# A change to a kernel

A Trainium2 kernel in raw Bass. Each change is traced through the code before it is run; then its result is given, and at the end why.

## The inputs

From the reference program:

~~~python
kernel_name = 'mk_rec_standalone_d1_rec_r8_b161b8'
~~~

The reference program's inputs, by name, type and shape:

~~~text
r_goby_idx: int32 [2048]
r_is_indel: int32 [2048]
r_matches_ref: int32 [2048]
r_from_seq: int32 [2048, 64]
r_to_seq: int32 [2048, 64]
r_count_fwd: int32 [2048]
r_count_rev: int32 [2048]
r_nwf_numbers: int32 [11, 2048, 32]
r_nwf_freqs: int32 [11, 2048, 32]
L0_rec_goby_emb: float32 [100, 4]
L0_rec_bool_emb: float32 [2, 2]
L0_rec_count_emb: float32 [12500, 5]
L0_rec_base_emb: float32 [85, 6]
L0_rec_seq_Wx: float32 [6, 256]
L0_rec_seq_Wh: float32 [64, 256]
L0_rec_seq_b: float32 [256]
L0_rec_nwf_num_emb: float32 [6, 1000, 4]
L0_rec_nwf_freq_emb: float32 [6, 1000, 4]
L0_rec_nwf_Wx: float32 [6, 8, 32]
L0_rec_nwf_Wh: float32 [6, 8, 32]
L0_rec_nwf_b: float32 [6, 32]
L0_rec_reduce_W: float32 [234, 64]
L0_rec_reduce_b: float32 [64]
~~~

## The kernel

This version passes the check below. Parts that the changes do not touch are left out, as marked.

~~~python
from contextlib import ExitStack
from itertools import zip_longest
import numpy as np
import concourse.bass as bass
from concourse import mybir
F32 = mybir.dt.float32
BF16 = mybir.dt.bfloat16
I32 = mybir.dt.int32
I16 = mybir.dt.int16
U8 = mybir.dt.uint8
ALU = mybir.AluOpType
ACT = mybir.ActivationFunctionType
P = 128
B = 2048
SLOTS = B // P
LANES = P
SEQ_T, NWF_T = 64, 32
TOK_ROWS = 96
SEQ_H, SEQ_E, VOCAB = 64, 6, 85
NWF_H, NWF_E, NWF_ROWS = 8, 8, 1000
FEATURES = 11
COLS = FEATURES * LANES
SETS = [(0, 2), (2, 2), (4, 2), (6, 2), (8, 1), (9, 2)]
NSETS = len(SETS)
# ... lines 25 to 36 stand in the diff
         ((1152, 256, ((5, 0, 256),)), (1024, 128, ((4, 0, 128),)))]
GATES = [(2, ACT.Tanh), (0, ACT.Sigmoid), (1, ACT.Sigmoid), (3, ACT.Sigmoid)]
FORGET = 2
PAIRS = []
for _m, (_f, _n) in enumerate(SETS):
    if _n == 2:
        PAIRS += [[(_ty, _m, (0, 1)), (_ty, _m, (2, 3))] for _ty in range(2)]
    else:
        PAIRS.append([(_ty, _m, (0, 1, 2, 3)) for _ty in range(2)])
NPAIRS = len(PAIRS)
ALL_PAIRS = NPAIRS * NWF_T
SET_LAST = [max(j for j, pair in enumerate(PAIRS) if pair[0][1] == m) for m in range(NSETS)]
SHARE = 2 * FEATURES * B // P
PAIRS_AT = [[] for _ in CELLS]
# ... lines 51 to 65 stand in the diff
    kind, step, k = CELLS[n]
# ... lines 67 to 72 stand in the diff
    _x = [("x", _r, _m) for _r, _m in SETS_AT[_n]]
    if CELLS[_n][0] == "seq":
        USES += [("gate", _n, 0), *_x, ("gate", _n, 1)]
        if later_seq(_n) is not None:
            USES.append(("sx", later_seq(_n)))
        USES.append(("gate", _n, 3))
    else:
        USES += [*_x, ("gate", _n, 0), ("gate", _n, 1), ("gate", _n, 3)]
    if _n == LAST_SEQ + 1:
# ... lines 82 to 96 stand in the diff
            return stack.enter_context(nc.sbuf_tensor(name, shape, dt))
        def sem(name):
            return ctx.enter_context(nc.semaphore(name))
# ... lines 100 to 106 stand in the diff
        seq_out_w = sb("seq_out_w", [P, OUT], F32)
        nwf_w = sb("nwf_w", [P, 2, NSETS, 4, 64], F32)
# ... lines 109 to 115 stand in the diff
        def gather_small(pool, places):
            for n, s in places:
                table = (goby_emb, bool_emb, bool_emb, count_emb, count_emb)[n]
                at, width = ((0, 4), (4, 2), (6, 2), (8, 5), (13, 5))[n]
                nc.gpsimd.indirect_dma_start(
# ... lines 121 to 128 stand in the diff
        seq_c = sb("seq_c", [P, 2, 2 * CH], F32)
        nwf_c = [sb(f"nwf_c{k}", [P, p[1] + q[1]], F32) for k, (p, q) in enumerate(PARTS)]
        nwf_x = sb("nwf_x", [P, 2, COLS], F32)
        seq_x = sb("seq_x", [P, X_RING, 2, CH], BF16)
        tok = sb("tok", [TOK_ROWS, 2, 4 * CH], BF16)
        seq_hot = sb("seq_hot", [TOK_ROWS, 2, 4 * CH], BF16)
        low = sb("low", [P, LOW_RING, 2, 4 * CH], BF16)
        high = sb("high", [P, HIGH_RING, 2, CH], U8)
        hot = sb("hot", [P, HOT_RING, 4, 2, CH], BF16)
        kept = sb("kept", [P, KEPT_RING, 2, CH], F32)
        gates = {g: sb(f"gate{g}", [P, 2, 2 * CH], F32) for g in (0, 1, 3)}
        ig = sb("ig", [P, 2 * CH], F32)
        tanh_c = sb("tanh_c", [P, 2 * CH], F32)
        raw = sb("raw", [P, 2, SHARE], I32)
        near = sb("near", [P, SHARE], I16)
        wrap = sb("wrap", [P, SHARE], I16)
        low_of = sb("low_of", [P, 2, SHARE], BF16)
        high_of = sb("high_of", [P, 2, SHARE], U8)
        W = SEQ_T * 2 * B // P
        tok_raw = gates[0][:, :, :].rearrange("p a c -> p (a c)").bitcast(I32)
        tok_near = gates[1][:, 0, :].bitcast(I16)
        tok_wrap = gates[1][:, 1, :].bitcast(I16)
        tok_of = gates[3][:, 0, :].bitcast(BF16)
        spare = kept[:, :, :, :].rearrange("p a b c -> p (a b c)")
        NT, XB = 2 * NSETS + 1, 4 * SEQ_H
        room = [0]
        def part_of(words):
            room[0] += words
            return spare[:, room[0] - words:room[0]]
        def by_table(flat):
            return flat.rearrange("p (n d) -> p n d", n=NT)
        tab_f, tab_r = by_table(part_of(NT * 32)), by_table(part_of(NT * 32))
# ... lines 161 to 173 stand in the diff
        s_few = sem("s_few")
        s_tokens = sem("s_tokens")
        s_cst = sem("s_cst")
        s_tables = sem("s_tables")
        s_x_w = sem("s_x_w")
        s_h_w = sem("s_h_w")
        s_rows = sem("s_rows")
        s_bias = sem("s_bias")
        s_late = sem("s_late")
        s_chain = sem("s_chain")
        s_few_idx = sem("s_few_idx")
        s_small_set = sem("s_small_set")
        tokens_made = sem("tokens_made")
        tokens_stored = sem("tokens_stored")
# ... lines 188 to 194 left out
        ab_done = sem("ab_done")
        f_ready = sem("f_ready")
        f_done = sem("f_done")
        low_here = [sem(f"low_here{n}") for n in range(LOW_RING)]
        high_here = [sem(f"high_here{n}") for n in range(HIGH_RING)]
        hot_ready = sem("hot_ready")
        looked_up = sem("looked_up")
        kept_ready = sem("kept_ready")
        ig_ready = sem("ig_ready")
        c_scaled = sem("c_scaled")
        c_ready = sem("c_ready")
        tanh_ready = sem("tanh_ready")
        h_ready = sem("h_ready")
# ... lines 208 to 215 stand in the diff
        def widths(n):
            kind, _, k = CELLS[n]
            return (CH, CH) if kind == "seq" else (PARTS[k][0][1], PARTS[k][1][1])
        def flat(bank):
            return bank[:, :, :].rearrange("p b c -> p (b c)")
        def in_sbuf(n):
            return slice(0, sum(widths(n)))
        def in_psum(n):
            wp, wq = widths(n)
            return slice(CH - wp, CH + wq)
        def h_of(n):
            kind, _, k = CELLS[n]
            return seq_h[:, k, :, :].rearrange("p b c -> p (b c)") if kind == "seq" else nwf_h[k][:, :]
        def c_of(n):
            kind, _, k = CELLS[n]
            return seq_c[:, k, :] if kind == "seq" else nwf_c[k][:, :]
        def begin_use(pe, what):
            at_least(pe, ab_done, USE[what] - 1)
            return ab[USE[what] % 2]
        def ab_is_done(eng, what):
            at_least(eng, ab_done, USE[what] + 1)
# ... lines 237 to 241 left out
        def in_range(dve, near, wrap, src, rows, to=None):
            link(dve, nc.vector.tensor_scalar(near, src, float(-rows), float(rows - 1), ALU.max, ALU.min))
            link(dve, nc.vector.tensor_scalar(wrap, near, 0.0, float(rows), ALU.is_lt, ALU.mult))
            return nc.vector.tensor_tensor(near if to is None else to, near, wrap, ALU.add)
        def make_few(dve):
# ... lines 247 to 253 stand in the diff
        def load_raw(sp, r):
            at_least(sp, digits_made, r - 1)
            sp.dma_start(raw[:, r % 2, :], indices[:, r, :]).then_inc(raw_here[r % 2], 16)
        def make_digits(dve, r):
            dve.wait_ge(raw_here[r % 2], 16 * (r // 2 + 1))
            link(dve, in_range(dve, near[:, :], wrap[:, :], raw[:, r % 2, :], NWF_ROWS))
            at_least(dve, digits_stored[r % 2], 32 * (r // 2))
            nc.vector.tensor_scalar(low_of[:, r % 2, :].bitcast(I16), near[:, :], 127, LOW_BITS,
                                    ALU.bitwise_and, ALU.bitwise_or)
            link(dve, nc.vector.tensor_scalar(wrap[:, :], near[:, :], 7, 7, ALU.logical_shift_right, ALU.bitwise_and))
            nc.vector.tensor_copy(high_of[:, r % 2, :], wrap[:, :]).then_inc(digits_made, 1)
        def store_digits(sp, r):
            sp.wait_ge(digits_made, r + 1)
            for to, of in ((low_dram, low_of), (high_dram, high_of)):
                sp.dma_start(to[r, :, :, :, :].rearrange("j g u c -> (j g u c)").rearrange("(p c) -> p c", p=P),
                             of[:, r % 2, :]).then_inc(digits_stored[r % 2], 16)
        def in_parts(dve, parts, left, rest):
            for part in range(3):
                link(dve, nc.vector.tensor_copy(parts(part), left))
                if part < 2:
                    link(dve, nc.vector.tensor_tensor(rest, left, parts(part), ALU.subtract))
                left, rest = rest, left
        def make_x_weights(dve):
            dve.wait_ge(s_cst, 16)
            dve.wait_ge(s_x_w, 16)
# ... lines 279 to 293 left out
        def load_tokens(sp, s):
            step, k = divmod(s, 2)
            at_least(sp, seq_hot_ready, s - 1)
            if s == 0:
                sp.wait_ge(tokens_stored, 16)
            sp.dma_start(tok[:, s % 2, :],
                         tok_dram[step:step + 1, 4 * k:4 * k + 4, :, :, :].rearrange("t h z o l -> t (h z o l)")
                         .to_broadcast([TOK_ROWS, 4 * CH])).then_inc(tok_here[s % 2], 16)
# ... lines 302 to 307 left out
        def seq_lookup(pe, s):
            at_least(pe, seq_hot_ready, s + 1)
            to = begin_use(pe, ("sx", s))
            view = seq_hot[:, s % 2, :].rearrange("p (q h z l) -> p q h z l", q=2, h=2, z=2)
            for q in range(2):
                for z in range(2):
                    for c in range(2):
                        last = nc.tensor.matmul(to[64 * z + 32 * c:64 * z + 32 * c + 32, q, :],
                                                seq_tab[0:TOK_ROWS, 32 * c:32 * c + 32], view[:, q, :, z, :],
                                                start=True, stop=True)
            last.then_inc(ab_ready, 1)
        def seq_store_x(act, s):
            act.wait_ge(ab_ready, USE["sx", s] + 1)
            nc.scalar.copy(seq_x[:, s % X_RING, :, :], ab[USE["sx", s] % 2][:, :, :]).then_inc(ab_done, 1)
        def load_pair(sp, p):
            step, j = divmod(p, NPAIRS)
            if j == 0:
                sp.wait_ge(digits_stored[step % 2], 32 * (step // 2 + 1))
            at_least(sp, hot_ready, p - LOW_RING + 1)
            sp.dma_start(low[:, p % LOW_RING, :, :],
                         low_dram[step:step + 1, j, :, :, :].rearrange("t (h g) u c -> t h (g u c)", h=2)
                         .to_broadcast([P, 2, 4 * CH])).then_inc(low_here[p % LOW_RING], 16)
            at_least(sp, kept_ready, p - HIGH_RING + 1)
            for g in range(4):
                sp.dma_start(high[32 * g:32 * g + 32, p % HIGH_RING, :, :].rearrange("p u c -> p (u c)"),
                             high_dram[step, j, g:g + 1, :, :].rearrange("g u c -> g (u c)")
                             .to_broadcast([32, 2 * CH])).then_inc(high_here[p % HIGH_RING], 16)
        def compare_pair(dve, p):
            at_least(dve, low_here[p % LOW_RING], 16 * (p // LOW_RING + 1))
            at_least(dve, looked_up, p - HOT_RING + 1)
            nc.vector.tensor_scalar(hot[:, p % HOT_RING, :, :, :].rearrange("p g u c -> p (g u c)"),
                                    low[:, p % LOW_RING, :, :].rearrange("p u c -> p (u c)"),
                                    cst[:, C_LOW:C_LOW + 1], None, ALU.is_equal).then_inc(hot_ready, 1)
        def look_up(pe, p):
            at_least(pe, hot_ready, p + 1)
            at_least(pe, kept_ready, p)
            for i, (ty, m, _) in enumerate(PAIRS[p % NPAIRS]):
                for part in range(3):
                    for g in range(4):
                        last = nc.tensor.matmul(e_ps[32 * g:32 * g + 32, i, :], tab[:, part, 2 * m + ty, :],
                                                hot[:, p % HOT_RING, g, i, :],
                                                start=(part == 0), stop=(part == 2))
            last.then_inc(looked_up, 1)
        def keep_wanted(dve, p):
            at_least(dve, high_here[p % HIGH_RING], 4 * 16 * (p // HIGH_RING + 1))
            at_least(dve, looked_up, p + 1)
            if p >= KEPT_RING:
                r, j = divmod(p - KEPT_RING, NPAIRS)
                dve.wait_ge(ab_ready, USE["x", r, PAIRS[j][0][1]] + 1)
            nc.vector.scalar_tensor_tensor(out=kept[:, p % KEPT_RING, :, :].rearrange("p u c -> p (u c)"),
# ... lines 358 to 360 left out
                                           op0=ALU.is_equal, op1=ALU.mult).then_inc(kept_ready, 1)
        def set_input(pe, r, m):
            first, last_pair = SET_LAST[m] - (SETS[m][1] == 2), SET_LAST[m]
            at_least(pe, kept_ready, NPAIRS * r + last_pair + 1)
            to = begin_use(pe, ("x", r, m))
# ... lines 366 to 368 left out
            for ty, k, q, p, i in units:
                last = nc.tensor.matmul(to[32 * q:32 * q + 32, 0, 0:n], cst[:, C_RED + 32 * ty:C_RED + 32 * ty + 32],
                                        kept[:, (NPAIRS * r + p) % KEPT_RING, i, k * n:(k + 1) * n],
                                        start=(ty == 0), stop=(ty == 1))
            last.then_inc(ab_ready, 1)
# ... lines 374 to 376 left out
        def store_x(act, r, m):
            f, count = SETS[m]
            what = ("x", r, m)
            act.wait_ge(ab_ready, USE[what] + 1)
            nc.scalar.copy(nwf_x[:, r % 2, f * LANES:(f + count) * LANES],
                           ab[USE[what] % 2][:, 0, 0:count * LANES]).then_inc(ab_done, 1)
# ... lines 383 to 385 left out
        def gate(pe, n, g):
            kind, step, k = CELLS[n]
            place = GATES[g][0]
            h = h_of(n)
            wp = widths(n)[0]
            if g == 0:
# ... lines 392 to 395 left out
                if step:
                    at_least(pe, h_ready, NUMBER[kind, step - 1, k] + 1)
                    if kind == "nwf":
                        pe.wait_ge(q_moved[k], 32 * step)
            if g == FORGET:
                at_least(pe, c_ready, n)
                bank = f_ps
            else:
                bank = begin_use(pe, ("gate", n, g))
            def tiles(lhs, rhs, spans, start, stop):
                for block, span in enumerate(spans):
                    if span is None:
                        continue
                    a, b = span
                    for half in range(2):
                        rows = slice(64 * half, 64 * half + 64)
                        to = 64 * (half ^ block)
                        cols = slice(CH - wp + a, CH - wp + b) if block == 0 else slice(CH + a, CH + b)
                        last = nc.tensor.matmul(flat(bank)[to:to + 64, cols], lhs(rows, half, block),
                                                rhs(rows, block, a, b), start=start, stop=stop)
                return last
            def h_rhs(rows, block, a, b):
                if kind == "nwf" and block:
                    return nwf_hq[k][rows, a:b]
                return h[rows, wp * block + a:wp * block + b]
# ... lines 421 to 438 stand in the diff
            wp = widths(n)[0]
            if kind == "seq":
                return [(block, CH * block, CH, None) for block in range(2)]
            return [(block, wp * block + a, c, nwf_bias[:, m, GATES[g][0]:GATES[g][0] + 1])
                    for block in range(2) for m, a, c in PARTS[k][block][2]]
        def at_h(to, of, parts, function):
            for block, a, c, bias in parts:
                for half in range(2):
                    rows = slice(64 * half, 64 * half + 64) if block else slice(0, P)
                    there = slice(64 - 64 * half, 128 - 64 * half) if block else rows
                    if block or not half:
                        last = nc.scalar.activation(to[rows, a:a + c], of[there, a:a + c], function,
                                                    bias=0.0 if bias is None else bias[there, :])
            return last
        def in_place(to, of, n, g):
            if CELLS[n][0] == "seq":
                return nc.scalar.activation(to, of, GATES[g][1])
            for _, a, c, bias in pieces(n, g):
                last = nc.scalar.activation(to[:, a:a + c], of[:, a:a + c], GATES[g][1], bias=bias)
            return last
        def activate(act, n, g):
            what = ("gate", n, g)
            act.wait_ge(ab_ready, USE[what] + 1)
            at_least(act, h_ready if g == 3 else ig_ready, n - 1)
            to, of = gates[g][:, n % 2, in_sbuf(n)], flat(ab[USE[what] % 2])[:, in_psum(n)]
            if g == 3 and CELLS[n][0] == "seq":
                last = at_h(to, of, pieces(n, g), GATES[g][1])
            else:
                last = in_place(to, of, n, g)
            last.then_inc(ab_done, 1)
# ... lines 469 to 472 left out
        def input_product(pool, n):
# ... lines 474 to 476 left out
            nc.gpsimd.tensor_tensor(ig[:, cols], gates[0][:, n % 2, cols], gates[1][:, n % 2, cols],
                                    ALU.mult).then_inc(ig_ready, 1)
        def scale_c(dve, n):
            if n == 0:
                dve.wait_ge(state_set, 1)
            dve.wait_ge(f_done, n + 1)
            f = flat(f_ps)[:, in_psum(n)]
            nc.vector.tensor_tensor(f, c_of(n), f, ALU.mult).then_inc(c_scaled, 1)
# ... lines 485 to 489 left out
        def tanh_of(act, n):
            wp, wq = widths(n)
            at_least(act, c_ready, n + 1)
            at_least(act, h_ready, n)
            if CELLS[n][0] == "seq":
                last = at_h(tanh_c[:, in_sbuf(n)], c_of(n), [(0, 0, wp, None), (1, wp, wq, None)], ACT.Tanh)
            else:
                last = nc.scalar.activation(tanh_c[:, in_sbuf(n)], c_of(n), ACT.Tanh)
            last.then_inc(tanh_ready, 1)
        def new_h(pool, n):
            cols = in_sbuf(n)
            at_least(pool, tanh_ready, n + 1)
            ab_is_done(pool, ("gate", n, 3))
            kind, step, k = CELLS[n]
            if kind == "nwf" and step:
# ... lines 505 to 512 stand in the diff
                .to_broadcast([P, NSETS * 4, 8, 8]), ALU.mult).then_inc(nwf_w_ready, 1)
        def move_q(sp, n):
            _, step, k = CELLS[n]
            wp, wq = widths(n)
            sp.wait_ge(h_ready, n + 1)
            for half in range(2):
                sp.dma_start(nwf_hq[k][64 * half:64 * half + 64, :], nwf_h[k][64 - 64 * half:128 - 64 * half, wp:wp + wq]
                             ).then_inc(q_moved[k], 16)
# ... lines 521 to 564 stand in the diff
                    if n >= 2 and CELLS[n - 2][0] == "nwf" and CELLS[n - 2][1] + 1 < NWF_T:
                        move_q(sp, n - 2)
                    if n - 1 in ROUND_AT:
# ... lines 568 to 580 stand in the diff
                                 y[:, 8 * z:8 * z + 8, :]).then_inc(y_stored, 16)
                sp.wait_ge(y_stored, 32)
# ... lines 583 to 594 stand in the diff
                    compare_pair(dve, p)
                for n in range(NCELLS):
                    if n:
                        add_c(dve, n - 1)
                    pairs = PAIRS_AT[n]
                    compared = [p + HOT_RING for p in pairs if p + HOT_RING < ALL_PAIRS]
                    for p in pairs[:1]:
                        keep_wanted(dve, p)
                    if later_seq(n) is not None:
# ... lines 604 to 619 stand in the diff
            def _(pool):
# ... lines 621 to 657 stand in the diff
                for n in range(NCELLS):
                    is_seq = CELLS[n][0] == "seq"
                    if not is_seq:
                        store_sets(act, n)
                    activate(act, n, 0)
# ... lines 663 to 673 left out
                    if n == LAST_SEQ + 1:
                        act.wait_ge(ab_ready, USE[("small",)] + 1)
                        act.wait_ge(hot_ready, ALL_PAIRS)
                        nc.scalar.copy(small, ab[USE[("small",)] % 2][:, 0, :]).then_inc(ab_done, 1)
                tanh_of(act, LAST)
            @block.tensor
# ... lines 680 to 686 stand in the diff
                        pe.wait_ge(nwf_w_ready, 2)
                    pairs = PAIRS_AT[n]
                    if CELLS[n][0] == "seq":
                        gate(pe, n, 0)
                        for p in pairs[:1]:
# ... lines 692 to 705 left out
                    if n == LAST_SEQ + 1:
                        pe.wait_ge(s_gather, 16 * len(SMALL))
                        to = begin_use(pe, ("small",))
                        rows = small_rows[:, :, :].rearrange("b s d -> b (s d)")
                        for q in range(4):
                            last = nc.tensor.transpose(to[:, 0, q * LANES:(q + 1) * LANES], rows[:, q * P:(q + 1) * P],
                                                       cst[:, C_ID:C_ID + P])
                        last.then_inc(ab_ready, 1)
# ... lines 714 to 729 stand in the diff
    p = np.arange(P)
    quarter, high, dim = p // 32, (p % 32) // 4, p % 4
    for ty in range(2):
        c[p, C_RED + 32 * ty + 8 * quarter + 4 * ty + dim] = 1.0
    c[:, C_DIAG:C_DIAG + 64] = (p[:, None] % 64) // 8 == np.arange(64)[None, :] // 8
# ... lines 735 to 740 stand in the diff
    return c
def laid_out(f):
    few = np.stack([f[k] for k in ("r_goby_idx", "r_is_indel", "r_matches_ref", "r_count_fwd", "r_count_rev")])
    seqs = np.stack([f["r_from_seq"], f["r_to_seq"]]).reshape(2, LANES, 2, 4, 2, SEQ_T)
    tokens = seqs.transpose(5, 2, 3, 0, 4, 1).reshape(P, SEQ_T * 2 * B // P)
    kinds = [f[k].reshape(FEATURES, LANES, 4, 4, NWF_T) for k in ("r_nwf_numbers", "r_nwf_freqs")]
    stream = np.empty((NWF_T, NPAIRS, 4, 2, CH), np.int32)
    for j, pair in enumerate(PAIRS):
        for u, (ty, m, quads) in enumerate(pair):
            first, count = SETS[m]
            unit = kinds[ty][first:first + count, :, quads[0]:quads[-1] + 1]
            stream[:, j, :, u, :] = unit.transpose(4, 3, 2, 0, 1).reshape(NWF_T, 4, CH)
    indices = stream.reshape(NWF_T, P, SHARE).transpose(1, 0, 2)
    tables = np.zeros((P, 2 * NSETS + 1, 32), np.float32)
    for ty, k in enumerate(("L0_rec_nwf_num_emb", "L0_rec_nwf_freq_emb")):
        for m in range(NSETS):
            for a in range(8):
                part = f[k][m, a * P:min((a + 1) * P, NWF_ROWS), :]
                tables[:part.shape[0], 2 * m + ty, 4 * a:4 * a + 4] = part
    tables[:VOCAB, 2 * NSETS, :SEQ_E] = f["L0_rec_base_emb"]
    seq_x_w = np.zeros((2, 64, 4 * SEQ_H), np.float32)
    seq_x_w[:, :X_ROWS, :] = np.tile(f["L0_rec_seq_Wx"], (9, 1))
    seq_x_w[:, X_ROWS:X_ROWS + 3, :] = f["L0_rec_seq_b"]
    seq_h_w = np.tile(f["L0_rec_seq_Wh"], (2, 1)).reshape(P, 4, SEQ_H)
    by_row = [np.tile(f[k].transpose(1, 0, 2).reshape(NWF_H, NSETS * 4, 8), (8, 1, 1))
              for k in ("L0_rec_nwf_Wh", "L0_rec_nwf_Wx")]
# ... lines 767 to 778 stand in the diff
    nc = bacc.Bacc("TRN2", target_bir_lowering=False, num_devices=1)
    arrays, args = {}, []
    for name, a in zip(_NAMES, laid_out({k: np.asarray(v) for k, v in inputs.items()})):
        a = np.ascontiguousarray(a)
        arrays[f"in_{name}"] = a
        args.append(nc.dram_tensor(f"in_{name}", a.shape, mybir.dt.from_np(a.dtype), kind="ExternalInput").ap())
    args.append(nc.dram_tensor("out_y", (B, OUT), F32, kind="ExternalOutput").ap())
# ... lines 786 to 788 left out
~~~

## The check

Each version is built for the chip and then run in the instruction-level simulator with its race detector on. The run must end, and the outputs must be finite and agree with the reference within bounds. A version can fail by a data race, a semaphore race, a deadlock, NaN or inf, wrong values, a read of memory that it has not written, or a refusal by the build. The simulator fills memory that was never written with NaN and refuses most reads of bytes that still belong to an earlier tile.

## Change 1, to the kernel above

~~~diff
--- before.py
+++ after.py
@@ -25,12 +25,12 @@
 OUT = 64
 CH = 512
 CELLS = []
-for _r in range(NWF_T + 1):
-    for _p in range(2):
-        if _r < NWF_T:
-            CELLS += [("seq", 2 * _r + _p, 0), ("seq", 2 * _r + _p, 1)]
-        if _r:
-            CELLS.append(("nwf", _r - 1, _p))
+for _r in range(NWF_T):
+    CELLS += [("seq", 2 * _r, 0), ("seq", 2 * _r, 1)]
+    if _r:
+        CELLS.append(("nwf", _r - 1, 1))
+    CELLS += [("seq", 2 * _r + 1, 0), ("seq", 2 * _r + 1, 1), ("nwf", _r, 0)]
+CELLS.append(("nwf", NWF_T - 1, 1))
 NCELLS = len(CELLS)
 NUMBER = {x: n for n, x in enumerate(CELLS)}
 PARTS = [((0, 512, ((0, 0, 256), (1, 256, 256))), (512, 512, ((2, 0, 256), (3, 256, 256)))),
@@ -51,15 +51,15 @@
 SETS_AT = [[] for _ in CELLS]
 for _r in range(NWF_T):
     _j = NPAIRS * _r
-    _share = [3, 3, 3, 2] if _r == 0 else [2, 2, 2, 2, 2, 1]
+    _share = [2, 2, 2, 2, 3] if _r == 0 else [2, 2, 1, 2, 2, 2]
     _first = NUMBER["seq", 2 * _r, 0]
     for _k, _n in enumerate(_share):
         PAIRS_AT[_first + _k] = list(range(_j, _j + _n))
         _j += _n
         SETS_AT[_first + _k + 1] += [(_r, m) for m in range(NSETS)
                                      if _j - _n <= NPAIRS * _r + SET_LAST[m] < _j]
-FIRST_ROUNDS = 2
-ROUND_AT = {(2 if _r == 2 else NUMBER["nwf", _r - 3, 1]): _r for _r in range(FIRST_ROUNDS, NWF_T)}
+FIRST_ROUNDS = 1
+ROUND_AT = {(0, 3)[_r - 1] if _r < 3 else NUMBER["nwf", _r - 3, 1]: _r for _r in range(FIRST_ROUNDS, NWF_T)}
 AHEAD, X_RING = 2, 3
 LOW_RING, HIGH_RING, HOT_RING, KEPT_RING = 4, 5, 2, 4
 def later_seq(n):
@@ -67,6 +67,7 @@
     s = 2 * step + k + AHEAD
     return s if kind == "seq" and s < 2 * SEQ_T else None
 LAST = NCELLS - 1
+FIRST_NWF = NUMBER["nwf", 0, 0]
 LAST_SEQ = NUMBER["seq", SEQ_T - 1, 1]
 USES = [("sx", _s) for _s in range(AHEAD)]
 for _n in range(NCELLS):
@@ -82,15 +83,13 @@
         USES.append(("small",))
 USE = {x: n for n, x in enumerate(USES)}
 LOW_BASE, LOW_BITS = 128.0, 0x4300
-SMALL_DIMS = 19
-REST = FEATURES * NWF_H + SMALL_DIMS
 X_ROWS = 9 * SEQ_E
-C_ID, C_RED, C_DIAG, C_LOW, C_HIGH, C_SEQ, C_XP, C_ALL = 0, 128, 192, 256, 257, 258, 259, 262
+C_ID, C_RED, C_DIAG, C_LOW, C_HIGH, C_SEQ, C_XP, C_SLOT, C_ALL = 0, 128, 192, 256, 257, 258, 259, 262, 266
 def at_least(eng, sem, value):
     if value > 0:
         eng.wait_ge(sem, value)
 def build(nc, few, tokens, indices, goby_emb, bool_emb, count_emb, tables, seq_x_w, seq_h_w, rows, bias, rest_rows,
-          seq_rows, consts, out):
+          seq_rows, dense_rows, consts, out):
     ctx = ExitStack()
     with ctx:
         def sb(name, shape, dt, stack=ctx):
@@ -100,7 +99,6 @@
         low_dram = nc.dram_tensor("low_digits", [NWF_T, NPAIRS, 4, 2, CH], BF16, kind="Internal").ap()
         high_dram = nc.dram_tensor("high_digits", [NWF_T, NPAIRS, 4, 2, CH], U8, kind="Internal").ap()
         tok_dram = nc.dram_tensor("seq_tokens", [SEQ_T, SLOTS // 2, 2, 2, LANES], BF16, kind="Internal").ap()
-        h_dram = nc.dram_tensor("last_h", [SLOTS, NWF_H, COLS], F32, kind="Internal").ap()
         cst = sb("cst", [P, C_ALL], F32)
         seq_wh = sb("seq_wh", [P, 4, SEQ_H], F32)
         seq_wx = sb("seq_wx", [P, 4, SEQ_H], BF16)
@@ -109,7 +107,7 @@
         nwf_bias = sb("nwf_bias", [P, NSETS, 4], F32)
         tab = sb("tab", [P, 3, 2 * NSETS, 32], BF16)
         seq_tab = sb("seq_tab", [P, 64], BF16)
-        rest_w = sb("rest_w", [REST, OUT], F32)
+        rest_w = sb("rest_w", [P, OUT], F32)
         small_rows = sb("small_rows", [P, SLOTS, 32], F32)
         few_idx = sb("few_idx", [P, 5, SLOTS], I32)
         nwf_rows = sb("nwf_rows", [P, 2, NSETS * 4, 8], F32)
@@ -121,8 +119,7 @@
                     out=small_rows[:, s, at:at + width], out_offset=None, in_=table,
                     in_offset=bass.IndirectOffsetOnAxis(ap=few_idx[:, n, s:s + 1], axis=0)).then_inc(s_gather, 16)
         SMALL = [(n, s) for n in range(5) for s in range(SLOTS)]
-        EARLY = 8
-        LATE = 1
+        FIRST_GATHER = 8
         seq_h = sb("seq_h", [P, 2, 2, CH], F32)
         nwf_h = [sb(f"nwf_h{k}", [P, p[1] + q[1]], F32) for k, (p, q) in enumerate(PARTS)]
         nwf_hq = [sb(f"nwf_hq{k}", [P, q[1]], F32) for k, (p, q) in enumerate(PARTS)]
@@ -161,13 +158,16 @@
         tab_p = part_of(3 * NT * 16).bitcast(BF16).rearrange("p (j n d) -> p j n d", j=3, n=NT)
         xb_f, xb_r, xb_s, xb_t = (part_of(XB) for _ in range(4))
         xb_p = part_of(3 * XB // 2).bitcast(BF16).rearrange("p (j c) -> p j c", j=3)
-        few_in = part_of(5 * SLOTS).bitcast(I32).rearrange("p (n s) -> p n s", n=5)
-        few_f = part_of(5 * SLOTS).rearrange("p (n s) -> p n s", n=5)
+        few_in = sb("few_in", [P, 5, SLOTS], I32)
+        few_f = sb("few_f", [P, 5, SLOTS], F32)
         end = low[:, :, :, :].rearrange("p a b c -> p (a b c)").bitcast(F32)
-        y_at, rest_at = 4 * LANES, 4 * LANES + SLOTS * OUT
+        y_at = 4 * LANES
+        rows_at = y_at + SLOTS * OUT
+        dense_at = rows_at + FEATURES * OUT
         small = end[:, 0:y_at]
-        y = end[:, y_at:rest_at].rearrange("b (s o) -> b s o", s=SLOTS)
-        rest = end[0:REST, rest_at:rest_at + B].rearrange("k (s b) -> k s b", s=SLOTS)
+        y = end[:, y_at:rows_at].rearrange("b (s o) -> b s o", s=SLOTS)
+        dense_row = end[:, rows_at:dense_at].rearrange("p (f o) -> p f o", f=FEATURES)
+        dense_w = end[:, dense_at:dense_at + 4 * FEATURES * OUT].rearrange("p (f s o) -> p f s o", f=FEATURES, s=4)
         ab = [ctx.enter_context(nc.psum_tensor(f"ab{n}", [P, 2, CH], F32)) for n in range(2)]
         f_ps = ctx.enter_context(nc.psum_tensor("f_ps", [P, 2, CH], F32))
         e_ps = ctx.enter_context(nc.psum_tensor("e_ps", [P, 2, CH], F32))
@@ -208,8 +208,8 @@
         q_moved = [sem(f"q_moved{k}") for k in range(2)]
         state_set = sem("state_set")
         nwf_w_ready = sem("nwf_w_ready")
-        h_in_dram = [sem(f"h_in_dram{c}") for c in range(2)]
-        rest_here = sem("rest_here")
+        dense_here = sem("dense_here")
+        dense_ready = sem("dense_ready")
         y_summed = sem("y_summed")
         y_ready = sem("y_ready")
         y_stored = sem("y_stored")
@@ -247,7 +247,7 @@
             dve.wait_ge(s_few, 16)
             for a, b, rows in ((0, 1, 100), (1, 3, 2), (3, 5, 12500)):
                 link(dve, in_range(dve, few_f[:, a:b, :], few_idx[:, a:b, :], few_in[:, a:b, :], rows))
-            nc.vector.tensor_copy(few_idx[:, :, :], few_f).then_inc(s_few_idx, 1)
+            nc.vector.tensor_copy(few_idx[:, :, :], few_f[:, :, :]).then_inc(s_few_idx, 1)
         def make_tokens(dve):
             dve.wait_ge(s_tokens, 16)
             in_range(dve, tok_near, tok_wrap, tok_raw, VOCAB, tok_of).then_inc(tokens_made, 1)
@@ -421,18 +421,20 @@
             if kind == "seq":
                 x = seq_x[:, (2 * step + k) % X_RING, :, :]
                 every = ((0, CH), (0, CH))
-                tiles(lambda rows, half, block: seq_wx[rows, place, :],
-                      lambda rows, block, a, b: x[rows, block, a:b], every, True, False)
-                last = tiles(lambda rows, half, block: seq_wh[rows, place, :], h_rhs, every, False, True)
+                last = tiles(lambda rows, half, block: seq_wx[rows, place, :],
+                             lambda rows, block, a, b: x[rows, block, a:b], every, True, not step)
+                if step:
+                    last = tiles(lambda rows, half, block: seq_wh[rows, place, :], h_rhs, every, False, True)
             else:
                 x = nwf_x[:, step % 2, :]
                 for sets in zip_longest(*(block[2] for block in PARTS[k])):
                     spans = [s and (s[1], s[1] + s[2]) for s in sets]
-                    tiles(lambda rows, half, block: nwf_w[rows, 1 - half, sets[block][0], place, :],
-                          lambda rows, block, a, b: x[rows, PARTS[k][block][0] + a:PARTS[k][block][0] + b],
-                          spans, True, False)
-                    last = tiles(lambda rows, half, block: nwf_w[rows, half, sets[block][0], place, :],
-                                 h_rhs, spans, False, True)
+                    last = tiles(lambda rows, half, block: nwf_w[rows, 1 - half, sets[block][0], place, :],
+                                 lambda rows, block, a, b: x[rows, PARTS[k][block][0] + a:PARTS[k][block][0] + b],
+                                 spans, True, not step)
+                    if step:
+                        last = tiles(lambda rows, half, block: nwf_w[rows, half, sets[block][0], place, :],
+                                     h_rhs, spans, False, True)
             last.then_inc(f_ready if g == FORGET else ab_ready, 1)
         def pieces(n, g):
             kind, _, k = CELLS[n]
@@ -505,8 +507,8 @@
                 pool.wait_ge(q_moved[k], 32 * step)
             nc.gpsimd.tensor_tensor(h_of(n), gates[3][:, n % 2, cols], tanh_c[:, cols],
                                     ALU.mult).then_inc(h_ready, 1)
-        def place_nwf_w(pool, z):
-            nc.gpsimd.tensor_tensor(
+        def place_nwf_w(dve, z):
+            nc.vector.tensor_tensor(
                 nwf_w[:, z, :, :, :].rearrange("p m g (s u) -> p (m g) s u", u=8),
                 nwf_rows[:, z, :, None, :].to_broadcast([P, NSETS * 4, 8, 8]),
                 cst[:, None, C_DIAG:C_DIAG + 64].rearrange("p o (s u) -> p o s u", u=8)
@@ -521,44 +523,47 @@
         def load_later(sp, p):
             if p < ALL_PAIRS:
                 load_pair(sp, p)
-        def regroup_h(queue, part):
-            kind, step, k = "nwf", NWF_T - 1, part
-            queue.wait_ge(h_ready, NUMBER[kind, step, k] + 1)
+        def place_dense_w(dve):
+            dve.wait_ge(dense_here, 16)
+            nc.vector.tensor_tensor(dense_w, dense_row[:, :, None, :].to_broadcast([P, FEATURES, 4, OUT]),
+                                    cst[:, None, C_SLOT:C_SLOT + 4, None].to_broadcast([P, FEATURES, 4, OUT]),
+                                    ALU.mult).then_inc(dense_ready, 1)
+        def dense_nwf(pe, k, last_part):
+            pe.wait_ge(h_ready, NUMBER["nwf", NWF_T - 1, k] + 1)
             (pat, wp, _), (qat, wq, _) = PARTS[k]
-            queue.dma_start(h_dram[:, :, pat:pat + wp].rearrange("s u c -> (s u) c"), nwf_h[k][:, 0:wp]
-                            ).then_inc(h_in_dram[k], 16)
-            for half in range(2):
-                queue.dma_start(h_dram[8 * half:8 * half + 8, :, qat:qat + wq].rearrange("s u c -> (s u) c"),
-                                nwf_h[k][64 - 64 * half:128 - 64 * half, wp:wp + wq]).then_inc(h_in_dram[k], 16)
-            queue.wait_ge(h_in_dram[k], 48)
-            for j in range(min(pat, qat) // LANES, (min(pat, qat) + wp + wq) // LANES):
-                queue.dma_start(rest[NWF_H * j:NWF_H * j + NWF_H, :, :],
-                                h_dram[:, :, j * LANES:(j + 1) * LANES].rearrange("s u b -> u s b")
-                                ).then_inc(rest_here, 16)
+            blocks = [(0, pat, wp, 0), (1, qat, wq, wp)]
+            for block, at, w, a in blocks:
+                for j in range(w // LANES):
+                    f = at // LANES + j
+                    for r in range(4):
+                        rows = slice(32 * r, 32 * r + 32)
+                        to = r ^ (2 * block)
+                        end_of_bank = last_part and block == 1 and j == w // LANES - 1 and to % 2 == 1
+                        last = nc.tensor.matmul(e_ps[:, to // 2, to % 2 * 256:to % 2 * 256 + 256],
+                                                nwf_h[k][rows, a + j * LANES:a + (j + 1) * LANES],
+                                                dense_w[rows, f, :, :].rearrange("p s o -> p (s o)"),
+                                                start=False, stop=end_of_bank, skip_group_check=True)
+            return last
         with nc.Block() as block:
             @block.sync
             def _(sp):
-                sp.dma_start(few_in, few).then_inc(s_few, 16)
-                sp.dma_start(tok_raw, tokens).then_inc(s_tokens, 16)
-                for r in range(FIRST_ROUNDS):
+                for r in range(2):
                     load_raw(sp, r)
-                sp.wait_ge(tokens_made, 1)
-                sp.dma_start(tok_dram.rearrange("t (k h) z o l -> (t k) (h z o l)", k=2), tok_of
-                             ).then_inc(tokens_stored, 16)
                 store_digits(sp, 0)
-                for s in range(2):
-                    load_tokens(sp, s)
-                load_pair(sp, 0)
-                store_digits(sp, 1)
-                for p in range(1, LOW_RING):
+                for p in range(LOW_RING):
                     load_pair(sp, p)
-                for r in range(FIRST_ROUNDS, FIRST_ROUNDS + 2):
-                    load_raw(sp, r)
+                sp.dma_start(few_in[:, :, :], few).then_inc(s_few, 16)
+                load_raw(sp, 2)
                 for s in range(2, 2 + AHEAD):
                     load_tokens(sp, s)
+                for dst, src in ((rest_w[:, :], rest_rows), (seq_out_w[:, :], seq_rows)):
+                    sp.dma_start(dst, src).then_inc(s_late, 16)
                 for n in range(NCELLS):
                     for p in PAIRS_AT[n]:
                         load_later(sp, p + LOW_RING)
+                    if n == LAST_SEQ + 1:
+                        sp.wait_ge(hot_ready, ALL_PAIRS)
+                        sp.dma_start(end[:, rows_at:dense_at], dense_rows).then_inc(dense_here, 16)
                     s = later_seq(n)
                     if s is not None and s + 2 < 2 * SEQ_T:
                         load_tokens(sp, s + 2)
@@ -568,13 +573,6 @@
                         store_digits(sp, ROUND_AT[n - 1])
                         if ROUND_AT[n - 1] + 2 < NWF_T:
                             load_raw(sp, ROUND_AT[n - 1] + 2)
-                ab_is_done(sp, ("small",))
-                for s in range(4):
-                    sp.dma_start(rest[FEATURES * NWF_H:REST, s::4, :],
-                                 small[32 * s:32 * s + SMALL_DIMS, :].rearrange("d (q b) -> d q b", q=4)
-                                 ).then_inc(rest_here, 16)
-                for part in range(2):
-                    regroup_h(sp, part)
                 for z in range(2):
                     sp.wait_ge(y_ready, z + 1)
                     sp.dma_start(out.rearrange("(b s) o -> b s o", s=SLOTS)[:, 8 * z:8 * z + 8, :],
@@ -583,12 +581,10 @@
             @block.vector
             def _(dve):
                 nc.vector.memset(seq_tab[:, :], 0.0)
-                make_few(dve)
+                make_digits(dve, 0)
                 make_tokens(dve)
-                make_digits(dve, 0)
                 make_x_weights(dve)
                 make_tables(dve)
-                make_digits(dve, 1)
                 for s in range(AHEAD):
                     seq_compare(dve, s)
                 for p in range(HOT_RING):
@@ -604,16 +600,23 @@
                         seq_compare(dve, later_seq(n))
                     if n in ROUND_AT:
                         make_digits(dve, ROUND_AT[n])
+                    if n == 1:
+                        make_few(dve)
+                        dve.wait_ge(s_rows, 16)
+                    elif n in (2, 3):
+                        place_nwf_w(dve, n - 2)
                     for p in compared[:2]:
                         compare_pair(dve, p)
                     for p in pairs[1:]:
                         keep_wanted(dve, p)
                     for p in compared[2:]:
                         compare_pair(dve, p)
+                    if n == LAST:
+                        place_dense_w(dve)
                     scale_c(dve, n)
                 add_c(dve, LAST)
+                dve.wait_ge(y_summed, 1)
                 for z in range(2):
-                    dve.wait_ge(y_summed, z + 1)
                     nc.vector.tensor_scalar(y[:, 8 * z:8 * z + 8, :].rearrange("b s o -> b (s o)"), e_ps[:, z, :],
                                             0.0, None, ALU.max).then_inc(y_ready, 1)
             @block.gpsimd
@@ -621,37 +624,37 @@
                 nc.gpsimd.memset(small_rows[:, :, :], 0.0).then_inc(s_small_set, 1)
                 pool.wait_ge(s_small_set, 1)
                 nc.gpsimd.memset(small_rows[:, :, 18:19], 1.0).then_inc(s_small_set, 1)
-                nc.gpsimd.memset(seq_h[:, :, :, :], 0.0)
                 nc.gpsimd.memset(seq_c[:, :, :], 0.0)
                 for k in range(2):
-                    nc.gpsimd.memset(nwf_h[k][:, :], 0.0)
-                    nc.gpsimd.memset(nwf_hq[k][:, :], 0.0)
                     last = nc.gpsimd.memset(nwf_c[k][:, :], 0.0)
                 last.then_inc(state_set, 1)
-                pool.wait_ge(s_cst, 16)
-                pool.wait_ge(s_rows, 16)
-                for z in range(2):
-                    place_nwf_w(pool, z)
                 pool.wait_ge(s_small_set, 2)
-                pool.wait_ge(s_few_idx, 1)
-                gather_small(pool, SMALL[:EARLY])
                 for n in range(NCELLS):
+                    if 0 < n <= FIRST_NWF:
+                        new_h(pool, n - 1)
                     if later_seq(n) is not None:
                         pool.wait_ge(seq_hot_ready, later_seq(n) + 1)
                     for p in PAIRS_AT[n][:2][-1:]:
                         pool.wait_ge(hot_ready, min(p + HOT_RING + 1, ALL_PAIRS))
                     input_product(pool, n)
-                    if n:
+                    if n > FIRST_NWF:
                         new_h(pool, n - 1)
-                    gather_small(pool, SMALL[EARLY + LATE * n:EARLY + LATE * (n + 1)])
+                    if n == FIRST_GATHER:
+                        pool.wait_ge(s_few_idx, 1)
+                    if n >= FIRST_GATHER:
+                        gather_small(pool, SMALL[n - FIRST_GATHER:n - FIRST_GATHER + 1])
                 new_h(pool, LAST)
             @block.scalar
             def _(act):
-                for dst, src, there in ((cst[:, :], consts, s_cst), (xb_f, seq_x_w, s_x_w),
+                for dst, src, there in ((tok_raw, tokens, s_tokens), (cst[:, :], consts, s_cst), (xb_f, seq_x_w, s_x_w),
                                         (tab_f, tables, s_tables), (seq_wh[:, :, :], seq_h_w, s_h_w),
-                                        (nwf_rows[:, :, :, :], rows, s_rows), (nwf_bias[:, :, :], bias, s_bias),
-                                        (rest_w[:, :], rest_rows, s_late), (seq_out_w[:, :], seq_rows, s_late)):
+                                        (nwf_rows[:, :, :, :], rows, s_rows), (nwf_bias[:, :, :], bias, s_bias)):
                     act.dma_start(dst, src).then_inc(there, 16)
+                act.wait_ge(tokens_made, 1)
+                act.dma_start(tok_dram.rearrange("t (k h) z o l -> (t k) (h z o l)", k=2), tok_of
+                              ).then_inc(tokens_stored, 16)
+                for s in range(AHEAD):
+                    load_tokens(act, s)
                 for s in range(AHEAD):
                     seq_store_x(act, s)
                 act.wait_ge(s_bias, 16)
@@ -680,7 +683,6 @@
             def _(pe):
                 for s in range(AHEAD):
                     seq_lookup(pe, s)
-                pe.wait_ge(state_set, 1)
                 pe.wait_ge(s_h_w, 16)
                 for n in range(NCELLS):
                     if n == NUMBER["nwf", 0, 0]:
@@ -714,16 +716,19 @@
                 y_ps = [e_ps[:, z, :].rearrange("b (s o) -> b s o", s=8) for z in range(2)]
                 pe.wait_ge(s_late, 32)
                 pe.wait_ge(h_ready, LAST_SEQ + 1)
+                pe.wait_ge(kept_ready, ALL_PAIRS)
                 for s in range(SLOTS):
                     k, block, at = s // 8, s % 8 // 4, s % 4 * LANES
                     nc.tensor.matmul(y_ps[s // 8][:, s % 8, :], seq_h[:, k, block, at:at + LANES], seq_out_w[:, :],
                                      start=(s % 8 == 0), stop=False, skip_group_check=True)
-                pe.wait_ge(rest_here, 16 * (4 + FEATURES))
+                ab_is_done(pe, ("small",))
                 for s in range(SLOTS):
-                    last = nc.tensor.matmul(y_ps[s // 8][:, s % 8, :], rest[:, s, :], rest_w[:, :],
-                                            start=False, stop=(s % 8 == 7), skip_group_check=True)
-                    if s % 8 == 7:
-                        last.then_inc(y_summed, 1)
+                    rows, at = slice(s % 4 * 32, s % 4 * 32 + 32), s // 4 * LANES
+                    nc.tensor.matmul(y_ps[s // 8][:, s % 8, :], small[rows, at:at + LANES], rest_w[rows, :],
+                                     start=False, stop=False, skip_group_check=True)
+                pe.wait_ge(dense_ready, 1)
+                dense_nwf(pe, 0, False)
+                dense_nwf(pe, 1, True).then_inc(y_summed, 1)
 def constants():
     c = np.zeros((P, C_ALL), np.float32)
     c[:, C_ID:C_ID + P] = np.eye(P, dtype=np.float32)
@@ -735,6 +740,7 @@
     c[:, C_LOW] = LOW_BASE + p
     c[:, C_HIGH] = high
     c[:, C_SEQ] = np.where(p < VOCAB, p, -1)
+    c[:, C_SLOT:C_SLOT + 4] = (p[:, None] % 32) // 8 == np.arange(4)[None, :]
     row = p % 64
     for j in range(3):
         c[:, C_XP + j] = (row // (3 * SEQ_E) == j) * (row < X_ROWS) + (row == X_ROWS + j)
@@ -767,12 +773,14 @@
     rows = np.stack([np.concatenate(by_row), np.concatenate(by_row[::-1])], axis=1)
     bias = np.tile(f["L0_rec_nwf_b"].reshape(NSETS, 4, NWF_H).transpose(2, 0, 1), (SLOTS, 1, 1))
     w, b = f["L0_rec_reduce_W"], f["L0_rec_reduce_b"]
-    rest_rows = np.concatenate([w[146:234], w[0:8], w[136:146], b[None, :]])
+    rest_rows = np.zeros((4, 32, OUT), np.float32)
+    rest_rows[:, :19] = np.concatenate([w[0:8], w[136:146], b[None, :]])
+    dense_rows = np.tile(w[146:234].reshape(FEATURES, NWF_H, OUT).transpose(1, 0, 2), (SLOTS, 1, 1))
     return [few.reshape(5, P, SLOTS).transpose(1, 0, 2), tokens, indices, f["L0_rec_goby_emb"], f["L0_rec_bool_emb"],
-            f["L0_rec_count_emb"], tables, seq_x_w.reshape(P, 4 * SEQ_H), seq_h_w, rows, bias, rest_rows, w[8:136],
-            constants()]
+            f["L0_rec_count_emb"], tables, seq_x_w.reshape(P, 4 * SEQ_H), seq_h_w, rows, bias, rest_rows.reshape(P, OUT), w[8:136],
+            dense_rows.reshape(P, FEATURES * OUT),            constants()]
 _NAMES = ["few", "tokens", "indices", "goby_emb", "bool_emb", "count_emb", "tables", "seq_x_w", "seq_h_w", "rows",
-          "bias", "rest_rows", "seq_rows", "consts"]
+          "bias", "rest_rows", "seq_rows", "dense_rows", "consts"]
 def kernel(**inputs):
     import concourse.bacc as bacc
     from concourse.bass_utils import run_bass_kernel_spmd
~~~

### Trace

1. Hunks in order.
- CELLS is reordered, with `_share`, `FIRST_ROUNDS` and `ROUND_AT` changed to suit, and `FIRST_NWF` is added.
- Constants gain `C_SLOT`; `build` gains `dense_rows`; `h_dram` goes.
- `rest_w` becomes [128, 64]; `few_in` and `few_f` get their own SBUF.
- The `end` overlay on `low` now holds `small`, `y`, `dense_row` and `dense_w`.
- `h_in_dram` and `rest_here` become `dense_here` and `dense_ready`.
- Gates skip the h product at step 0, and the h memsets go.
- `place_nwf_w` moves to DVE; `regroup_h` becomes `place_dense_w` and `dense_nwf`.
- The SP, DVE, Pool, ACT and PE streams are reordered.
- Host packing gives `rest_rows` as four 32-row blocks and adds `dense_rows`.

2. Cell numbers. Round 0 gives seq cells 0 to 3 and nwf(0,0)=4. Round 1 gives 5, 6, nwf(0,1)=7, 8, 9, nwf(1,0)=10. The end is LAST_SEQ=189, nwf(31,0)=190, nwf(31,1)=191, so NCELLS=192. NPAIRS=11 and SET_LAST is 1,3,5,7,8,10.
Round 0 puts pairs 0,1 | 2,3 | 4,5 | 6,7 | 8,9,10 at cells 0 to 4, so set 3 arrives at cell 4 and sets 4,5 at cell 5. For an nwf cell USES lists `*_x` before gate 0, so cell 4 has sets 0 to 3 and cell 7 has 4 and 5.
Round 1: set 2 at cell 9, sets 3,4 at 10, set 5 at 11; nwf(1,0)=10 and nwf(1,1)=13 are served. Round 31 starts at 185 and set 5 lands at 191, inside the list.

3. Can `keep_wanted` wait on a use that PE reaches only later? Pair 10 (cell 4) needs pair 6's set 3, at the head of cell 4, which needs keep 7 from cell 3. Pair 12 (cell 5) needs set 4 at cell 5, which needs keep 8. Pair 19 (cell 9) needs set 2 at cell 9, which needs keep 16 at cell 8. Pair 21 (cell 10) needs set 3 at cell 10, which needs keep 18. Each dependency points backward. In three-pair cell 4, compare 11 needs lookup of 9, which needs keep 8, already issued. There is no cycle here.

4. Digit rounds. `ROUND_AT` is 0→1, 3→2, 7→3, then every 6 cells. `store_digits(1)` runs on SP at n=1, before pair 11 is loaded at n=3 (p=7). Round 2 is stored at n=4 and needed at n=9; from round 3 on, round r is stored at 6r-10 and needed at 6r-3. `load_raw(3)` follows `digits_made` 2, and `raw[0]` is refilled for round 2 only after `digits_made` 1. Each increment is ordered behind the earlier wait on that semaphore.

5. Prologue. ACT loads `tok_raw` (gate 0's bytes) and stores `tok_of` (gate 3's bytes). Could an activation overwrite them early? ACT waits `tokens_made`, and `load_tokens(act, 0)` waits `tokens_stored` 16, both before any `activate`. SP's `load_tokens(2)` waits `seq_hot_ready` 1, which follows DVE's use of token load 0, so `tok_here[0]` is ordered. `make_few` at cell 1 waits `s_few`; SP issues that after `load_pair(3)`, which needs only digits already made.

6. Removed memsets: is any h read unwritten? The h product and the h wait are under `if step`, and `stop` is `not step`. `h_rhs` is the reader of `nwf_hq`, so it runs only after `q_moved`. `new_h` writes every column of `in_sbuf(n)`. The c tiles keep their memset, and `scale_c(0)` waits `state_set`. This closes.

7. Moved `place_nwf_w`: DVE has waited `s_cst` in `make_x_weights` and `s_rows` at n=1; the writes at n=2,3 precede PE's `nwf_w_ready` 2 at cell 4. The operands keep the three free dimensions they had.

8. Pool order. For n of 1 to 4, `new_h(n-1)` precedes `input_product(n)`. It needs `tanh_of(n-1)`, thus `add_c(n-1)`, thus ig from the previous Pool trip. ACT's printed waits are `ig_ready`/`h_ready` at n-1, so none needs the product of trip n. From cell 5 the old order returns; SP's `move_q` at n=6 waits h of cell 4, made on trip 5, whose compare of 14 uses a load SP issued at n=4. Gathers run at n=8..87, 80 in all, before PE's wait at 190.

9. Overlay and space. `low` is 8192 words; offsets are 512, 1536, 2240 and an end at 5056. SP waits `hot_ready` 352 before the dense DMA, so every compare has read `low`. DVE waits `dense_here` before writing `dense_w`, and PE waits `dense_ready`. SBUF grows by 656 bytes per partition; the listed tensors total about 192 KiB, under the 208 KiB that the Trainium skill calls usable.

10. Dense algebra. Partition 8s+u holds slot s. Block 1 has its halves swapped, and `to = r ^ (2 * block)` undoes that. `to` 3 goes to bank 1, columns 256:512, which is slots 12 to 15. `C_SLOT` selects (p%32)//8, so each slot receives only its own rows. For part 1, f is 9, 10 and 8, matching 1152 and 1024. `small` row 32*(s%4)+d meets `rest_w` repeated per quarter; pad rows 19..31 are zero. Host order matches `_NAMES` and the arguments.

11. PSUM. PE now waits `kept_ready` 352 before overwriting `e_ps`. The first matmul per bank has `start=True`; later ones overwrite or add. DVE waits `y_summed` after the last matmul, so both banks are complete.

12. Row tiles. The small products use K=32 at partitions 0, 32, 64, 96 into one bank and all quadrants; `dense_nwf` likewise sends r=0 and r=1 to the same bank. The Trainium skill's PSUM page warns that writes from different row tiles into one bank × quadrant can collide on silicon. No wait separates these matmuls. The same skill has MATMULs start and complete in program order, so the sums are well defined if the checker honours PE queue order. Whether the detector models row-tile overlap is not shown, so this stays open as a possible B.

13. Weighing. Waits, rings, overlays, shapes and algebra agree throughout. The riskiest new access is the row-tiled accumulation into `e_ps`; against its DVE reader it is closed by `dense_nwf(pe, 1, True).then_inc(y_summed, 1)`, and among the matmuls themselves only PE order covers it. The forecast is a pass, with a PSUM conflict as the main alternative.

Verdict before the run: it passes the check (chance of passing: 62 in 100).

### Result

The version failed with a data race.

~~~text
PsumBankConflict: PSUM bank conflict (core 0): PE WRITE(e_ps) and the earlier PE WRITE(e_ps) both use PSUM bank 6, partitions 0-31, and nothing orders them: the earlier instruction is PE instruction #18117 and engine PE is only synchronized with PE instructions through #18076. PSUM collision: two Tensor Engine matmuls from different row tiles (stationary operands at SBUF partitions 0 and 32, tiling mode 32x128) write the same PSUM bank quadrant (partitions 0-127 and 0-127) without ordering. The PE array runs different row tiles of one tiling mode concurrently; on trn2 this is NRT error 1004 (PSUM_COLLISION) at 4 or more fp32 columns per matmul and silently wrong sums at 1-2 columns.
Prior Instruction I-34219 :  PE Matmult wait:S[ab_done]>=893 out=[dt.float32@e_ps_set:[[1024, 128], [1, 64]]] in=[dt.float32@rest_w_set:[[64, 32], [1, 64]], dt.float32@low_set:[[8192, 32], [1, 128]]] start_tensor_calc=False stop_tensor_calc=False tile_size=(32, 128) tile_position=(0, 0) 
Current Instruction I-34220 :  PE Matmult out=[dt.float32@e_ps_set+64:[[1024, 128], [1, 64]]] in=[dt.float32@rest_w_set+2048:[[64, 32], [1, 64]], dt.float32@low_set+262144:[[8192, 32], [1, 128]]] start_tensor_calc=False stop_tensor_calc=False tile_size=(32, 128) tile_position=(32, 0) 
~~~

## Trying a fix

Step 12 of the trace found it: the row-0 and row-32 `rest_w` matmuls, slots 0 and 1 into bank 6, are I-34219 and I-34220, and the detector does model row tiles. `dense_nwf` has the same slip, so every change of row tile needs a completed-semaphore wait.

~~~diff
--- before.py
+++ after.py
@@ -533,16 +533,17 @@
             (pat, wp, _), (qat, wq, _) = PARTS[k]
             blocks = [(0, pat, wp, 0), (1, qat, wq, wp)]
-            for block, at, w, a in blocks:
-                for j in range(w // LANES):
-                    f = at // LANES + j
-                    for r in range(4):
-                        rows = slice(32 * r, 32 * r + 32)
-                        to = r ^ (2 * block)
-                        end_of_bank = last_part and block == 1 and j == w // LANES - 1 and to % 2 == 1
+            for r in range(4):
+                rows = slice(32 * r, 32 * r + 32)
+                pe.wait_ge(y_summed, 4 + 4 * k + r)
+                for block, at, w, a in blocks:
+                    to = r ^ (2 * block)
+                    for j in range(w // LANES):
+                        f = at // LANES + j
+                        end_of_bank = last_part and r == 3 and j == w // LANES - 1
                         last = nc.tensor.matmul(e_ps[:, to // 2, to % 2 * 256:to % 2 * 256 + 256],
                                                 nwf_h[k][rows, a + j * LANES:a + (j + 1) * LANES],
                                                 dense_w[rows, f, :, :].rearrange("p s o -> p (s o)"),
                                                 start=False, stop=end_of_bank, skip_group_check=True)
-            return last
+                last.then_inc(y_summed, 1)
         with nc.Block() as block:
             @block.sync
@@ -616,5 +617,5 @@
                     scale_c(dve, n)
                 add_c(dve, LAST)
-                dve.wait_ge(y_summed, 1)
+                dve.wait_ge(y_summed, 12)
                 for z in range(2):
                     nc.vector.tensor_scalar(y[:, 8 * z:8 * z + 8, :].rearrange("b s o -> b (s o)"), e_ps[:, z, :],
@@ -723,11 +724,15 @@
                                      start=(s % 8 == 0), stop=False, skip_group_check=True)
                 ab_is_done(pe, ("small",))
-                for s in range(SLOTS):
-                    rows, at = slice(s % 4 * 32, s % 4 * 32 + 32), s // 4 * LANES
-                    nc.tensor.matmul(y_ps[s // 8][:, s % 8, :], small[rows, at:at + LANES], rest_w[rows, :],
-                                     start=False, stop=False, skip_group_check=True)
+                for r in range(4):
+                    rows = slice(32 * r, 32 * r + 32)
+                    at_least(pe, y_summed, r)
+                    for s in range(r, SLOTS, 4):
+                        at = s // 4 * LANES
+                        last = nc.tensor.matmul(y_ps[s // 8][:, s % 8, :], small[rows, at:at + LANES], rest_w[rows, :],
+                                                start=False, stop=False, skip_group_check=True)
+                    last.then_inc(y_summed, 1)
                 pe.wait_ge(dense_ready, 1)
                 dense_nwf(pe, 0, False)
-                dense_nwf(pe, 1, True).then_inc(y_summed, 1)
+                dense_nwf(pe, 1, True)
 def constants():
     c = np.zeros((P, C_ALL), np.float32)
~~~

Twelve phases, four small and eight dense, each use one row tile and end with one increment of `y_summed`; every later phase waits for the preceding count, and DVE waits for 12. No semaphore or space is added. At `r == 3` the stop flags fall on the last write to each bank. The remaining risk is a hidden fault in the dense products, which the failing run never reached; their algebra agrees with the packing, so a pass is likely. Chance of passing: 88 in 100.

The patched version passed the check.

The pass bears out the row-tile waits for the small and dense products together; neither hunk was run alone, and the patched version was not run on a chip. The fault is cured: each phase uses one row tile, and every later phase, which again writes both banks, waits for the preceding count. What is given up is overlap of row tiles with different target banks. "every change of row tile needs a completed-semaphore wait" is too wide: `tiles` changes row tile safely with `to = 64 * (half ^ block)`.

## Why change 1 failed

The deciding rule is in the message and on the PSUM page that step 12 names: different row tiles of one tiling mode run concurrently and may not write one bank and quadrant together, so software must order them. Disjoint columns do not help. Before the change, `rest[:, s, :]` was one operand starting at partition 0, which left a single row tile. A chip would meet the fault too: the small products have 64 columns and the dense ones 256, and the page gives error 1004 at four or more fp32 columns.

The trace in hindsight. Step 12 reached the place and even noted that "No wait separates these matmuls", naming both the small products and `dense_nwf`. It then set "MATMULs start and complete in program order" against the row-tile warning and left the matter open. That order does not stop overlap: the TensorE page has row-packed matmuls starting about 4 ns apart, and the PSUM page makes exactly this case an exception needing synchronization. The slices `s % 4 * 32` and `32 * r`, with one bank as target, were enough to forecast a failure.

Step 13 repeated the slip with "only PE order covers it": PE order is all there was, and it does not cover two row tiles on one bank and quadrant. Its "agree throughout" was therefore false of the waits.

The code that stayed offered a contrast. In `tiles`, the two halves are different row tiles too, but `to = 64 * (half ^ block)` keeps them in different quadrants within a bank. The patched version instead orders the phases of both products by `y_summed`.

To carry over. When a change issues matmuls whose operands start at different partitions (0, 32, 64, 96), check that different row tiles of one tiling mode never write one PSUM bank and quadrant without a semaphore wait or an explicit drain between them; queue order and disjoint columns do not protect them.
